# A change to a kernel

A Trainium2 kernel in Tile for eight cores. Each change is traced through the code before it is run; then its result is given, and at the end why.

## The inputs

From the reference program:

~~~python
kernel_name = 'mk_seq_postln_d1_jaxref_r2_a32420'
~~~

The reference program's inputs, by name, type and shape, before any split over the cores:

~~~text
L0_attn_x: bfloat16 [1, 8192, 512]
L0_attn_W_in: bfloat16 [512, 1536]
L0_attn_b_in: bfloat16 [1536]
L0_attn_short_w: bfloat16 [1536, 3]
L0_attn_short_b: bfloat16 [1536]
L0_attn_W1: bfloat16 [3, 64]
L0_attn_b1: bfloat16 [64]
L0_attn_f1: bfloat16 [64]
L0_attn_W2: bfloat16 [64, 64]
L0_attn_b2: bfloat16 [64]
L0_attn_f2: bfloat16 [64]
L0_attn_W3: bfloat16 [64, 512]
L0_attn_b3: bfloat16 [512]
L0_attn_filter_bias: bfloat16 [512]
L0_attn_W_out: bfloat16 [512, 512]
L0_attn_b_out: bfloat16 [512]
L0_ffn_controller: bfloat16 [512, 32, 4]
L0_ffn_f1: bfloat16 [512, 32, 4, 32]
L0_ffn_bias: bfloat16 [32, 4, 32]
L0_ffn_f2: bfloat16 [32, 4, 32, 512]
~~~

## The kernel

This version passes the check below. Lines that stand in the diff are not repeated here, as marked.

~~~python
import math
import numpy as np
import ml_dtypes
from concourse import mybir
import concourse.bass as bass
from concourse.kernels.custom_comms.mesh import tile_mesh_alltoall_device, tile_mesh_allgather_device
L = 8192
N = 2 * L
D = 512
G8 = [list(range(8))]
BF = mybir.dt.bfloat16
F32 = mybir.dt.float32
ACT = mybir.ActivationFunctionType
ALU = mybir.AluOpType
AX = mybir.AxisListType
MAGIC = 12582912.0
def input_shard_spec():
    return {}
def _bf(a):
    return np.ascontiguousarray(a).astype(ml_dtypes.bfloat16)
def _constants():
    n1 = np.arange(64)[:, None]
    k1 = np.arange(64)[None]
    f1 = np.exp(-2j * np.pi * n1 * (k1 + 0.5) / 128)
    F1 = _bf(np.concatenate([f1.real, f1.imag], axis=1))
    n2 = np.arange(128)[:, None, None]
    kk = np.arange(64)[None, :, None]
    k2 = np.arange(128)[None, None]
    g = np.exp(-2j * np.pi * ((n2 * (2 * kk + 1 + 256 * k2)) % (2 * N)) / (2 * N))
    G = _bf(np.stack([g.real, g.imag], axis=2).reshape(128, 64 * 256))
    a = np.arange(128)
    f = np.exp(2j * np.pi * ((a[:, None] * a[None]) % 128) / 128)
    F = _bf(np.concatenate([f.real, f.imag], axis=1))
    k = np.arange(64)[:, None, None]
    t1 = np.arange(128)[None, :, None]
    t2 = np.arange(64)[None, None]
    th = 2 * np.pi * (((t1 + 128 * t2) * (2 * k + 1)) % (2 * N)) / (2 * N)
    H = _bf(np.stack([2.0 / N * np.cos(th), -2.0 / N * np.sin(th)], axis=1).reshape(128, 128 * 64))
    j = (L - 1 - np.arange(L)).astype(np.float32)
    t = (j / np.float32(L - 1)).astype(np.float32)
    ang = (np.float32(2.0 * math.pi) * j / np.float32(L)).astype(np.float32)
    phase = (np.float32(0.0001) * ang).astype(np.float32)
    c = np.cos(phase).astype(np.float32)
    s = (-np.sin(phase)).astype(np.float32)
    def split(v, n):
        out = []
        r = v.astype(np.float32)
        for _ in range(n):
            h = r.astype(ml_dtypes.bfloat16)
            out.append(h)
            r = r - h.astype(np.float32)
        return out
    pe = np.stack(split(t, 3) + split(c, 3) + split(s, 3))
    PE = np.ascontiguousarray(pe.reshape(9, 8, 1024).transpose(1, 0, 2))
    pc = np.zeros((8, 128, 16), np.float32)
    for r in range(8):
        for n in range(8):
            pc[r, :, n] = -t[1024 * r + 128 * n + np.arange(128)]
        pc[r, :, 8] = 0.0 if r == 0 else 1.0
    dmax, dmin = (math.log(0.01) / 0.3, math.log(0.01) / 1.5)
# ... lines 61 to 83 stand in the diff
        cur = [0]
        def at(shape, dt, name, off):
# ... lines 86 to 243 stand in the diff
            nc.tensor.transpose(
                tps[:, 24 + 12 * a : 36 + 12 * a],
                rowW[:].rearrange("m (p a) -> m a p", a=3)[:, a, :],
                ident[0:12, 0:12],
# ... lines 248 to 262 stand in the diff
            for k in range(4):
                nc.tensor.transpose(tp4[:, k, :], xres[:, T, 128 * k : 128 * k + 128], ident)
# ... lines 265 to 301 stand in the diff
                            lhsT=uT[:, m, 128 * n + a : 128 * n + a + 128],
                            rhs=dg[:, 3 * m + a, :],
                            start=False,
                            stop=(ct == 3 and a == 2),
                            skip_group_check=True,
                        )
# ... lines 308 to 405 stand in the diff
                for t in range(8):
                    for q in range(2):
                        t1 = 64 * h + 32 * q + 8 * tb + t
                        nc.tensor.matmul(
                            p[64 * q : 64 * q + 64, t, :], lhsT=C[:, t1, :], rhs=H[:, t1, :], start=True, stop=True
                        )
                dst = Ys[h][:].rearrange("p s (u t) -> p t s u", t=32)[:, 8 * tb : 8 * tb + 8]
                src = p[:].rearrange("p t (s u) -> p t s u", u=8)
                for hh in range(2):
                    tsl = slice(4 * hh, 4 * hh + 4)
                    if hh == 0:
# ... lines 417 to 424 stand in the diff
            nc.vector.bn_stats(st[:], p[:])
            nc.vector.bn_aggr(mv[:], st[:])
            rs = sp.tile([128, 2], F32, name="rs")
            nc.scalar.activation(rs[:, 0:1], mv[:, 1:2], ACT.Sqrt, bias=epst[:])
# ... lines 429 to 446 stand in the diff
                p = ps([128, 512])
                nc.tensor.matmul(p[:], lhsT=ident, rhs=xres[:, T, :], start=True, stop=False)
                nc.tensor.matmul(p[:], lhsT=ones[:], rhs=borow[:], start=False, stop=False)
                for k in range(4):
# ... lines 451 to 467 stand in the diff
                lt[:],
                mx[:].unsqueeze(2).broadcast_to([128, 16, 32]),
                op=ALU.is_equal,
            )
# ... lines 472 to 478 stand in the diff
                banks = [ps([128, 4, 128]) for _ in range(4)]
                for k in range(4):
                    for g in range(4):
                        nc.tensor.matmul(
                            banks[g][:, k, :],
                            lhsT=x1[32 * g : 32 * g + 32, T, 128 * k : 128 * k + 128],
                            rhs=pm[32 * g : 32 * g + 32, t, :],
                            start=True,
                            stop=True,
                            tile_position=(32 * g, 0),
                        )
                for g in range(4):
                    dst = dT[h][:, :, :, 4 * t + g]
                    if g % 2 == 0:
# ... lines 493 to 498 stand in the diff
                    b = 8 * b8 + bb
                    nc.tensor.matmul(
                        p[:, bb], lhsT=fb[:], rhs=ident[0:32, b : b + 1].broadcast_to([32, 64]), start=True, stop=False
                    )
                    for k in range(4):
                        nc.tensor.matmul(
                            p[:, bb],
                            lhsT=f1w[:, k, 128 * b : 128 * b + 128],
                            rhs=dT[h][:, k, 4 * b : 4 * b + 4, :],
                            start=False,
                            stop=k == 3,
                        )
                nc.vector.scalar_tensor_tensor(
# ... lines 512 to 518 stand in the diff
            for c in range(16):
                p = ps([128, 512])
                for bp in range(2):
                    nc.tensor.matmul(
                        p[64 * bp : 64 * bp + 64, :], lhsT=inn[h][:, 2 * c + bp, :], rhs=f2w[:, 2 * c + bp, :], start=True, stop=True
                    )
                st2 = sp.tile([128, 512], BF, name="st2")
                if c % 2 == 0:
                    nc.scalar.copy(st2[:], p[:])
# ... lines 528 to 533 stand in the diff
                for g in range(4):
                    gs = slice(32 * g, 32 * g + 32)
                    nc.tensor.matmul(p[gs, :], lhsT=ident[:, gs], rhs=x1[:, T, :], start=True, stop=False)
                for g in range(4):
                    gs = slice(32 * g, 32 * g + 32)
                    nc.tensor.matmul(
                        p[gs, :],
                        lhsT=pmT[h][:, 128 * t + 32 * g : 128 * t + 32 * g + 32],
                        rhs=int2[h][:, 4 * t + g, :],
                        start=False,
# ... lines 544 to 549 stand in the diff
                og[:, 4 * h : 4 * h + 4, :].rearrange("p t d -> p (t d)"),
                "R p c -> S R p c",
                replica_groups=G8,
            )
            ov = out[0, :, :].rearrange("(r a t h q i) d -> h q a r t i d", r=8, a=2, t=4, h=2, q=2, i=32)
            for t in range(4):
                q, a = t // 2, t % 2
                for r in range(8):
                    (nc.sync if r % 2 == 0 else nc.scalar).dma_start(
# ... lines 559 to 563 stand in the diff
~~~

## The check

Each version is built for the chip and then run in the instruction-level simulator with its race detector on. The run must end, and the outputs must be finite and agree with the reference within bounds. A version can fail by a data race, a semaphore race, a deadlock, NaN or inf, wrong values, a read of memory that it has not written, or a refusal by the build. The simulator fills memory that was never written with NaN and refuses most reads of bytes that still belong to an earlier tile. Tile gives a tile its slot at its first write; tiles of one tag take their slots in the order in which the code first writes them, while other ready work may be reordered; a deadlock over slots is found when the kernel is built. The race detector takes semaphore waits and drains, with what follows from them, as order. Queue order serves between TensorE's matmuls and transposes, except in the row-tile case below; on another engine it does not order a compute instruction's write after an earlier compute instruction's read, whatever the distance. It also counts as data races, when nothing orders them, two engines on one PSUM bank and 32-partition quadrant, reads included; two matmuls from different row tiles of one tiling mode into one bank and quadrant; and two Pool instructions in which different Q7 cores both read or both write the same 16 partitions, the cores being counted from each operand's start partition. A wait on an engine's compute instruction covers its earlier compute instructions. Most reads of SBUF or PSUM bytes last written under another tensor's name are refused, padding included.

## Change 1, to the kernel above

~~~diff
--- before.py
+++ after.py
@@ -61,23 +61,24 @@
     deltas = np.abs(np.linspace(dmax, dmin, D).astype(np.float32)).astype(np.float32)
     DL = np.ascontiguousarray(np.broadcast_to(deltas, (128, D)))
     tie = np.linspace(0.0, 1e-6, 32).astype(np.float32)
-    TIE = np.ascontiguousarray(np.broadcast_to(tie, (128, 32)))
+    TIE = np.broadcast_to(tie, (128, 32))
     ident = np.eye(128)
     bd = (np.arange(128)[:, None] // 32 == (np.arange(64)[None] // 16)).astype(np.float32)
-    IM = _bf(np.concatenate([ident, bd], axis=1))
-    return dict(F1=F1, G=G, F=F, H=H, PE=PE, PC=pc, DL=DL, TIE=TIE, IM=IM)
+    F1p = np.concatenate([F1, np.zeros((64, 128), F1.dtype)], axis=0)
+    CB = np.concatenate([_bf(ident), _bf(bd), F1p, F], axis=1)
+    CF = np.ascontiguousarray(np.concatenate([DL, TIE], axis=1))
+    return dict(CB=CB, CF=CF, G=G, H=H, PE=PE, PC=pc)
 def kernel(tc, ins, outs):
     nc = tc.nc
     out = outs[0]
     cn = {k: nc.inline_tensor(v, "hyc_" + k) for k, v in _constants().items()}
-    i = {k[3:] if False else k: v for k, v in ins.items()}
+    i = ins
     x = i["L0_attn_x"]
     KB = 1024
     with (
         tc.sbuf_pool(name="main", bufs=1) as mp,
         tc.sbuf_pool(name="tmp", bufs=2) as tp,
-        tc.sbuf_pool(name="small", bufs=2) as sp,
-        tc.sbuf_pool(name="sp1", bufs=1) as sp1,
+        tc.sbuf_pool(name="small", bufs=4) as sp,
         tc.psum_pool(name="ps", bufs=8) as pp,
         tc.tile_pool(name="dr", bufs=1, space=bass.MemoryType.DRAM) as dp,
     ):
@@ -86,158 +87,145 @@
             return mp.tile(shape, dt, name=name, offset=int(off))
         def persist(shape, dt, name):
             sz = int(np.prod(shape[1:])) * mybir.dt.size(dt)
-            sz = (sz + 31) // 32 * 32
             t = at(shape, dt, name, cur[0])
-            cur[0] += sz
+            cur[0] += (sz + 31) // 32 * 32
             return t
         def ps(shape, dt=F32):
             return pp.tile(shape, dt, name="ps", tag="ps")
         pid = nc.sync.partition_id()
-        F1 = persist([64, 128], BF, "F1")
-        Fc = persist([128, 256], BF, "Fc")
-        IM = persist([128, 192], BF, "IM")
-        ident = IM[:, 0:128]
-        TIE = persist([128, 32], F32, "TIE")
+        CB = persist([128, 576], BF, "CB")
+        ident = CB[:, 0:128]
+        bdmask = CB[:, 128:192]
+        F1 = CB[0:64, 192:320]
+        Fc = CB[:, 320:576]
+        CF = persist([128, 544], F32, "CF")
+        DL = CF[:, 0:512]
+        TIE = CF[:, 512:544]
         PC = persist([128, 16], F32, "PC")
-        pe = persist([9, 1024], BF, "pe")
         W1e = persist([9, 64], BF, "W1e")
         W2b = persist([64, 64], BF, "W2b")
         W2f = persist([64, 64], F32, "W2f")
         hv = persist([64, 4], BF, "hv")
         hvf = persist([64, 4], F32, "hvf")
-        W3e = persist([65, 512], BF, "W3e")
         rowA = persist([24, 128], BF, "rowA")
         rowW = persist([12, 384], BF, "rowW")
         vec = persist([128, 60], F32, "vec")
-        sbrow = persist([1, 1024], BF, "sbrow")
-        borow = persist([1, 512], BF, "borow")
-        ones = persist([1, 128], BF, "ones")
         fbias = persist([128, 1], BF, "fbias")
         fbiasf = persist([128, 1], F32, "fbiasf")
+        epst = persist([128, 1], F32, "epst")
+        ones = persist([1, 128], BF, "ones")
+        borow = persist([1, 512], BF, "borow")
+        fb = persist([32, 128], BF, "fb")
         ctrl = persist([128, 4, 128], BF, "ctrl")
-        xh = persist([2, 512], BF, "xh")
         xres = persist([128, 8, 512], BF, "xres")
-        x0s = persist([128, 4, 4, 256], BF, "x0s")
         WO = persist([128, 4, 512], BF, "WO")
-        fb = persist([32, 128], BF, "fb")
-        epst = persist([128, 1], F32, "epst")
-        P0 = (cur[0] + 1023) // 1024 * 1024
-        oG = P0
-        oK = oG + 32 * KB
-        o1 = oK + 16 * KB
-        G = at([128, 64, 256], BF, "G", oG)
-        Ks = at([128, 64, 2, 64], BF, "Ks", oK)
-        uT = at([128, 12, 1028], BF, "uT", o1)
-        oxT = o1 + 25 * KB
-        xT = at([128, 4, 1028], BF, "xT", oxT)
-        oW = oxT + 8 * KB + 512
-        Win = at([128, 4, 1536], BF, "Win", oW)
-        odg = oW + 12 * KB
-        dg = at([128, 36, 128], BF, "dg", odg)
-        ovx = odg + 9 * KB
-        kt = at([128, 8, 512], BF, "kt", ovx)
-        oA = ovx + 11 * KB
-        DL = at([128, 512], F32, "DL", oA + 20 * KB)
-        oX = oA + 24 * KB
-        xinK = at([64, 128, 64], BF, "xinK", oX)
-        oEnd = oX + 16 * KB
+        Wx0 = persist([128, 4, 4, 128], BF, "Wx0")
+        dg0 = persist([128, 12, 128], BF, "dg0")
+        rX = cur[0]
+        xT = persist([128, 4, 1028], BF, "xT")
+        cur[0] = (cur[0] + 1023) // 1024 * 1024
+        def region(kb):
+            o = cur[0]
+            cur[0] += int(kb * KB)
+            return o
+        rF = region(32)
+        rG = region(32)
+        rK = region(16)
+        rZ = region(32)
+        rA = region(24)
+        rS = region(17)
+        uT = at([128, 8, 1028], BF, "uT", rF)
+        Wvx = at([128, 4, 1024], BF, "Wvx", rF + 16 * KB + 128)
+        dg = at([128, 24, 128], BF, "dg", rF + 24 * KB + 128)
+        sbrow = at([1, 1024], BF, "sbrow", rF + 30 * KB)
+        G = at([128, 64, 256], BF, "G", rG)
+        xinK = at([64, 128, 64], BF, "xinK", rK)
+        xinX = at([64, 128, 64], BF, "xinX", rZ)
+        kt = at([128, 8, 512], BF, "kt", rZ + 16 * KB)
+        vx = at([128, 8, 512], BF, "vx", rZ + 24 * KB)
+        pe = at([9, 1024], BF, "pe", rA + 16 * KB)
+        W3e = at([65, 512], BF, "W3e", rA + 18 * KB)
+        h2 = at([65, 1024], BF, "h2", rA + 20 * KB)
+        xh = at([2, 512], BF, "xh", rA + 22 * KB)
+        Wst = at([128, 4, 512], BF, "Wst", rS)
         ld = nc.sync.dma_start
+        ld2 = nc.scalar.dma_start
+        W1 = i["L0_attn_W1"]
         ld(out=pe[:], in_=cn["PE"][bass.ds(pid, 1), :, :].rearrange("a k t -> (a k) t"))
-        W1 = i["L0_attn_W1"]
-        for r in range(3):
-            ld(out=W1e[3 * r : 3 * r + 3, :], in_=W1[r : r + 1, :].broadcast_to([3, 64]))
-        ld(out=W2b[:], in_=i["L0_attn_W2"][:, :])
+        ld2(out=W1e[:], in_=W1[:, :].unsqueeze(1).broadcast_to([3, 3, 64]))
         for c, nme in enumerate(("b1", "f1", "b2", "f2")):
-            ld(out=hv[:, c : c + 1], in_=i["L0_attn_" + nme][:].rearrange("(p o) -> p o", o=1))
-        ld(out=PC[:], in_=cn["PC"][bass.ds(pid, 1), :, :].rearrange("a p c -> (a p) c"))
-        ld(out=IM[:], in_=cn["IM"][:, :])
+            ld2(out=hv[:, c : c + 1], in_=i["L0_attn_" + nme][:].rearrange("(p o) -> p o", o=1))
+        ld2(out=W2b[:], in_=i["L0_attn_W2"][:, :])
         xv = x[0, bass.ds(pid * 1024, 1024), :].rearrange(
             "(a t h q i) d -> h q a t i d", a=2, t=4, h=2, q=2, i=32
         )
+        ld2(out=CB[:], in_=cn["CB"][:, :])
         for T in range(8):
             h, q, a = T // 4, (T // 2) % 2, T % 2
-            for t in range(4):
-                nc.sync.dma_start(out=xres[32 * t : 32 * t + 32, T, :], in_=xv[h, q, a, t])
+            ld(out=xres[:, T, :], in_=xv[h, q, a])
+        Wv = i["L0_attn_W_in"]
+        pid7 = (pid + 7) % 8
+        ld(out=xh[:], in_=x[0, bass.ds(pid7 * 1024 + 1022, 2), :])
+        for k in range(4):
+            ld(out=Wvx[:, k, :], in_=Wv[128 * k : 128 * k + 128, 512:1536])
+        ld(out=PC[:], in_=cn["PC"][bass.ds(pid, 1), :, :].rearrange("a p c -> (a p) c"))
+        ld(out=CF[:], in_=cn["CF"][:, :])
         ld(out=W3e[0:64, :], in_=i["L0_attn_W3"][:, :])
         ld(out=W3e[64:65, :], in_=i["L0_attn_b3"][:].rearrange("(o d) -> o d", o=1))
-        ld(out=DL[:], in_=cn["DL"][:, :])
-        Wv = i["L0_attn_W_in"]
-        for k in range(4):
-            nc.scalar.dma_start(out=Win[:, k, :], in_=Wv[128 * k : 128 * k + 128, :])
-        Wx0 = at([128, 4, 4, 128], BF, "Wx0", oEnd)
-        for k in range(4):
-            wsrc = Win[:, k, 0:512].rearrange("p (r m j) -> p m r j", r=8, m=4, j=16)
-            for m in range(4):
-                nc.gpsimd.tensor_copy(Wx0[:, k, m, :].rearrange("p (r j) -> p r j", j=16), wsrc[:, m])
-        pid7 = (pid + 7) % 8
-        ld(out=xh[:], in_=x[0, bass.ds(pid7 * 1024 + 1022, 2), :])
-        def chrows(v, dst, r0):
-            ld(out=dst[r0 + 4 : r0 + 12, 0:128], in_=v[512:1536].rearrange("(m p) -> m p", p=128))
-            for k in range(4):
-                ld(
-                    out=dst[r0 + k : r0 + k + 1, 0:128],
-                    in_=v[0:512].rearrange("(o r k j) -> k o r j", o=1, r=8, k=4, j=16)[k],
-                )
-        chrows(i["L0_attn_b_in"], rowA, 0)
-        chrows(i["L0_attn_short_b"], rowA, 12)
+        def chrows(v, r0):
+            ld(out=rowA[r0 + 4 : r0 + 12, :], in_=v[512:1536].rearrange("(m p) -> m p", p=128))
+            ld(out=rowA[r0 : r0 + 4, :], in_=v[0:512].rearrange("(r k j) -> k r j", r=8, k=4, j=16))
+        chrows(i["L0_attn_b_in"], 0)
+        chrows(i["L0_attn_short_b"], 12)
         sw = i["L0_attn_short_w"]
         ld(out=rowW[4:12, :], in_=sw[512:1536, :].rearrange("(m p) a -> m (p a)", p=128))
-        for k in range(4):
-            ld(
-                out=rowW[k : k + 1, :],
-                in_=sw[0:512, :].rearrange("(o r k j) a -> k o r (j a)", o=1, r=8, k=4, j=16)[k],
-            )
+        ld(out=rowW[0:4, :], in_=sw[0:512, :].rearrange("(r k j) a -> k r (j a)", r=8, k=4, j=16))
         ld(out=sbrow[:], in_=i["L0_attn_short_b"][512:1536].rearrange("(o d) -> o d", o=1))
+        for c in range(4):
+            ld(out=G[:, 16 * c : 16 * c + 16, :], in_=cn["G"][:, 4096 * c : 4096 * c + 4096].rearrange("p (k c) -> p k c", c=256))
+        ld(out=Wst[:], in_=Wv[:, 0:512].rearrange("(k p) c -> p k c", p=128))
         ld(out=borow[:], in_=i["L0_attn_b_out"][:].rearrange("(o d) -> o d", o=1))
         fbv = i["L0_attn_filter_bias"][bass.ds(pid * 64, 64)].rearrange("(p o) -> p o", o=1)
         ld(out=fbias[0:64, :], in_=fbv)
         ld(out=fbias[64:128, :], in_=fbv)
-        ld(out=F1[:], in_=cn["F1"][:, :])
-        for c in range(4):
-            ld(out=G[:, 16 * c : 16 * c + 16, :], in_=cn["G"][:, 4096 * c : 4096 * c + 4096].rearrange("p (k c) -> p k c", c=256))
-        ld(out=Fc[:], in_=cn["F"][:, :])
-        wov = i["L0_attn_W_out"][:, :].rearrange("(r k j) o -> r k j o", r=8, k=4, j=16)
-        for r in range(8):
-            for k in range(4):
-                ld(out=WO[16 * r : 16 * r + 16, k, :], in_=wov[r, k])
+        wov = i["L0_attn_W_out"][:, :].rearrange("(r k j) o -> k r j o", r=8, k=4, j=16)
+        for k in range(4):
+            ld(out=WO[:, k, :], in_=wov[k])
         ld(out=ctrl[:], in_=i["L0_ffn_controller"][:, :, :].rearrange("(k p) e s -> p k (e s)", p=128))
-        ld(out=TIE[:], in_=cn["TIE"][:, :])
         ld(out=fb[:], in_=i["L0_ffn_bias"][:, :, :].rearrange("e s f -> e (s f)"))
         nc.vector.memset(ones[:], 1.0)
+        nc.vector.memset(epst[:], 1e-5)
+        nc.vector.memset(h2[64:65, :], 1.0)
         nc.vector.tensor_copy(W2f[:], W2b[:])
         nc.vector.tensor_copy(hvf[:], hv[:])
-        nc.vector.tensor_scalar(hvf[:, 1:2], hvf[:, 1:2], 1.0 / (2 * math.pi), None, op0=ALU.mult)
-        nc.vector.tensor_scalar(hvf[:, 3:4], hvf[:, 3:4], 1.0 / (2 * math.pi), None, op0=ALU.mult)
-        nc.vector.tensor_tensor(hvf[:, 0:1], hvf[:, 0:1], hvf[:, 1:2], op=ALU.mult)
-        nc.vector.tensor_tensor(hvf[:, 2:3], hvf[:, 2:3], hvf[:, 3:4], op=ALU.mult)
-        h2 = at([65, 1024], BF, "h2", oA + 22 * KB)
-        nc.vector.memset(h2[64:65, :], 1.0)
+        nc.vector.tensor_scalar(hvf[:, 1:4:2], hvf[:, 1:4:2], 1.0 / (2 * math.pi), None, op0=ALU.mult)
+        nc.vector.tensor_tensor(hvf[:, 0:4:2], hvf[:, 0:4:2], hvf[:, 1:4:2], op=ALU.mult)
+        def sin_layer(z, col, c, dst):
+            zf = at([64, 512], F32, "zf%d%d" % (c, col), rA + 2 * KB * c)
+            rd = at([64, 512], F32, "rd%d%d" % (c, col), rA + 4 * KB + 2 * KB * c)
+            nc.vector.tensor_scalar(
+                zf[:], z, hvf[:, col + 1 : col + 2], hvf[:, col : col + 1], op0=ALU.mult, op1=ALU.add
+            )
+            nc.vector.tensor_scalar(rd[:], zf[:], MAGIC, -MAGIC, op0=ALU.add, op1=ALU.add)
+            nc.vector.tensor_tensor(zf[:], zf[:], rd[:], op=ALU.subtract)
+            nc.scalar.activation(dst, zf[:], ACT.Sin, scale=6.2831845)
+        h1 = [at([64, 512], F32, "h1%d" % c, rA + 8 * KB + 2 * KB * c) for c in range(2)]
         for c in range(2):
-            cs = slice(512 * c, 512 * c + 512)
-            def sin_layer(z, col, dst):
-                zf = at([64, 512], F32, "zf%d%d" % (c, col), oA + 2 * KB * c + 8 * KB * (col // 2))
-                rd = at([64, 512], F32, "rd%d%d" % (c, col), oA + 4 * KB + 2 * KB * c + 8 * KB * (col // 2))
-                nc.vector.tensor_scalar(
-                    zf[:], z, hvf[:, col + 1 : col + 2], hvf[:, col : col + 1], op0=ALU.mult, op1=ALU.add
-                )
-                nc.vector.tensor_scalar(rd[:], zf[:], MAGIC, -MAGIC, op0=ALU.add, op1=ALU.add)
-                nc.vector.tensor_tensor(zf[:], zf[:], rd[:], op=ALU.subtract)
-                nc.scalar.activation(dst, zf[:], ACT.Sin, scale=6.2831845)
             z1 = ps([64, 512])
-            nc.tensor.matmul(z1[:], lhsT=W1e[:], rhs=pe[:, cs], start=True, stop=True)
-            h1 = at([64, 512], F32, "h1%d" % c, oA + 16 * KB + 2 * KB * c)
-            sin_layer(z1[:], 0, h1[:])
+            nc.tensor.matmul(z1[:], lhsT=W1e[:], rhs=pe[:, 512 * c : 512 * c + 512], start=True, stop=True)
+            sin_layer(z1[:], 0, c, h1[c][:])
+        for c in range(2):
             z2 = ps([64, 512])
-            nc.tensor.matmul(z2[:], lhsT=W2f[:], rhs=h1[:], start=True, stop=True)
-            sin_layer(z2[:], 2, h2[0:64, cs])
+            nc.tensor.matmul(z2[:], lhsT=W2f[:], rhs=h1[c][:], start=True, stop=True)
+            sin_layer(z2[:], 2, c, h2[0:64, 512 * c : 512 * c + 512])
         for n in range(8):
-            dec = at([128, 512], F32, "dec%d" % n, oA + 2 * KB * n)
-            nc.scalar.activation(dec[:], DL[:], ACT.Exp, scale=PC[:, n : n + 1])
+            dec = at([128, 512], F32, "dec%d" % n, rA + 2 * KB * n)
+            nc.scalar.activation(dec[:], DL, ACT.Exp, scale=PC[:, n : n + 1])
             kp = ps([128, 512])
             nc.tensor.matmul(kp[:], lhsT=h2[:, 128 * n : 128 * n + 128], rhs=W3e[:], start=True, stop=True)
             nc.vector.tensor_tensor(kt[:, n, :], kp[:], dec[:], op=ALU.mult)
         A2A = "R p n (S c) -> S (R n) p c"
-        tile_mesh_einops(tc, xinK[:], kt[:], A2A)
+        exchange(tc, xinK[:], kt[:], A2A)
         tps = ps([128, 64], BF)
         nc.tensor.transpose(tps[:, 0:24], rowA[:], ident[0:24, 0:24])
         for a in range(3):
@@ -248,15 +236,18 @@
             )
         nc.vector.tensor_copy(vec[:], tps[:, 0:60])
         nc.vector.tensor_copy(fbiasf[:], fbias[:])
-        for m in range(12):
+        def diag(m, a):
+            return dg0[:, 3 * m + a, :] if m < 4 else dg[:, 3 * (m - 4) + a, :]
+        for m in range(4, 16):
+            m = m % 12
             for a in range(3):
                 nc.gpsimd.tensor_scalar(
-                    dg[:, 3 * m + a, :], ident, vec[:, 24 + 12 * a + m : 25 + 12 * a + m], None, op0=ALU.mult
+                    diag(m, a), ident, vec[:, 24 + 12 * a + m : 25 + 12 * a + m], None, op0=ALU.mult
                 )
         for k in range(4):
-            hp = ps([128, 8], BF)
-            nc.tensor.transpose(hp[:, 0:2], xh[:, 128 * k : 128 * k + 128], ident[0:2, 0:2])
-            nc.vector.tensor_copy(xT[:, k, 0:2], hp[:, 0:2])
+            wsrc = Wst[:, k, :].rearrange("p (r m j) -> p m r j", r=8, m=4, j=16)
+            for m in range(4):
+                nc.gpsimd.tensor_copy(Wx0[:, k, m, :].rearrange("p (r j) -> p r j", j=16), wsrc[:, m])
         for T in range(8):
             h, q, a = T // 4, (T // 2) % 2, T % 2
             tp4 = ps([128, 4, 128], BF)
@@ -265,37 +256,44 @@
             dst = xT[:, :, 2:1026].rearrange("p k (a t h q i) -> p k a t h q i", a=2, t=4, h=2, q=2, i=32)[:, :, a, :, h, q, :]
             src = tp4[:].rearrange("p k (t i) -> p k t i", i=32)
             for k in range(4):
-                eng = nc.vector if k % 2 == 0 else nc.scalar
-                (nc.vector.tensor_copy if k % 2 == 0 else nc.scalar.copy)(dst[:, k], src[:, k])
+                if k < 2:
+                    nc.vector.tensor_copy(dst[:, k], src[:, k])
+                else:
+                    nc.scalar.copy(dst[:, k], src[:, k])
+        hp = ps([128, 4, 2], BF)
+        for k in range(4):
+            nc.tensor.transpose(hp[:, k, :], xh[:, 128 * k : 128 * k + 128], ident[0:2, 0:2])
+        nc.vector.tensor_copy(xT[:, :, 0:2], hp[:])
         def wcols(m, k):
-            if m < 4:
-                return Wx0[:, k, m, :]
-            return Win[:, k, 128 * m : 128 * m + 128]
-        def u_tile(m):
-            for c in range(2):
-                up = ps([128, 512])
+            return Wx0[:, k, m, :] if m < 4 else Wvx[:, k, 128 * (m - 4) : 128 * (m - 4) + 128]
+        def u_chunk(dst, m, c):
+            up = ps([128, 512])
+            for k in range(4):
+                nc.tensor.matmul(
+                    up[:], lhsT=wcols(m, k), rhs=xT[:, k, 2 + 512 * c : 514 + 512 * c], start=k == 0, stop=k == 3
+                )
+            o = dst[:, 2 + 512 * c : 514 + 512 * c]
+            if m % 3 < 2:
+                nc.scalar.activation(o, up[:], ACT.Identity, bias=vec[:, m : m + 1])
+            else:
+                nc.vector.tensor_scalar(o, up[:], vec[:, m : m + 1], None, op0=ALU.add)
+        def u_halo(dst, ms):
+            p = ps([128, 8, 2])
+            for mi, m in enumerate(ms):
                 for k in range(4):
-                    nc.tensor.matmul(
-                        up[:], lhsT=wcols(m, k), rhs=xT[:, k, 2 + 512 * c : 514 + 512 * c], start=k == 0, stop=k == 3
-                    )
-                nc.scalar.activation(uT[:, m, 2 + 512 * c : 514 + 512 * c], up[:], ACT.Identity, bias=vec[:, m : m + 1])
-            hp = ps([128, 8])
-            for k in range(4):
-                nc.tensor.matmul(hp[:, 0:2], lhsT=wcols(m, k), rhs=xT[:, k, 0:2], start=k == 0, stop=k == 3)
-            nc.vector.tensor_scalar(
-                uT[:, m, 0:2], hp[:, 0:2], vec[:, m : m + 1], PC[:, 8:9], op0=ALU.add, op1=ALU.mult
-            )
-        for m in range(4, 12):
-            u_tile(m)
-        vx = at([128, 8, 512], BF, "vx", ovx)
-        for n in range(8):
+                    nc.tensor.matmul(p[:, mi, :], lhsT=wcols(m, k), rhs=xT[:, k, 0:2], start=k == 0, stop=k == 3)
+            for mi, m in enumerate(ms):
+                nc.vector.tensor_scalar(
+                    dst[:, mi, 0:2], p[:, mi, :], vec[:, m : m + 1], PC[:, 8:9], op0=ALU.add, op1=ALU.mult
+                )
+        def conv_vx(n):
             pv = [ps([128, 512]) for _ in range(2)]
             for s in range(2):
                 nc.tensor.matmul(
                     pv[s][:], lhsT=ones[:], rhs=sbrow[:, 512 * s : 512 * s + 512], start=True, stop=False, skip_group_check=True
                 )
                 for ct in range(4):
-                    m = 4 + 4 * s + ct
+                    m = 4 * s + ct
                     for a in range(3):
                         nc.tensor.matmul(
                             pv[s][:, 128 * ct : 128 * ct + 128],
@@ -308,98 +306,107 @@
             x1s = tp.tile([128, 512], BF, name="x1s")
             nc.scalar.copy(x1s[:], pv[0][:])
             nc.vector.tensor_tensor(vx[:, n, :], pv[1][:], x1s[:], op=ALU.mult)
-        def s1(xin, A):
-            for c4 in range(16):
+        u_halo(uT, range(4, 12))
+        for c in range(2):
+            for m in range(4, 12):
+                u_chunk(uT[:, m - 4, :], m, c)
+            for n in range(4 * c, 4 * c + 4):
+                conv_vx(n)
+        sent = exchange(tc, xinX[:], vx[:], A2A)
+        f1w = at([128, 4, 4096], BF, "f1w", rF)
+        f1v = i["L0_ffn_f1"][:, :, :, :].rearrange("(k p) e s f -> p k (e s f)", p=128)
+        for k in range(4):
+            after(tc, ld(out=f1w[:, k, :], in_=f1v[:, k, :]), sent)
+        def s1(xin, A, hc):
+            for c4 in range(8):
                 p = ps([128, 4, 2, 64])
                 for c in range(4):
-                    nc.tensor.matmul(
-                        p[:, c], lhsT=xin[:, :, 4 * c4 + c], rhs=F1[:], start=True, stop=True
-                    )
+                    nc.tensor.matmul(p[:, c], lhsT=xin[:, :, 32 * hc + 4 * c4 + c], rhs=F1, start=True, stop=True)
                 dst = A[:, :, 1:3, 4 * c4 : 4 * c4 + 4].rearrange("p k r c -> p c r k")
                 for r in range(2):
                     if r == 0:
                         nc.scalar.copy(dst[:, :, r], p[:, :, r])
                     else:
                         nc.vector.tensor_copy(dst[:, :, r], p[:, :, r])
-            for k4 in range(4):
-                ksl = slice(16 * k4, 16 * k4 + 16)
+            for k4 in range(2):
+                ksl = slice(32 * k4, 32 * k4 + 32)
                 nc.vector.tensor_scalar(A[:, ksl, 0, :], A[:, ksl, 2, :], -1.0, None, op0=ALU.mult)
-        def s2(A, k4):
-            p = ps([128, 4, 2, 64])
-            for kk in range(4):
-                k = 4 * k4 + kk
+        def s2(A, k8):
+            p = ps([128, 8, 2, 32])
+            for kk in range(8):
+                k = 8 * k8 + kk
                 nc.tensor.matmul(p[:, kk], lhsT=G[:, k, 0:128], rhs=A[:, k, 1:3, :], start=True, stop=False)
                 nc.tensor.matmul(p[:, kk], lhsT=G[:, k, 128:256], rhs=A[:, k, 0:2, :], start=False, stop=True)
             return p
-        AK = at([128, 64, 3, 64], BF, "AK", oA)
-        s1(xinK, AK)
-        for k4 in range(16):
-            p = s2(AK, k4)
-            ksl = slice(4 * k4, 4 * k4 + 4)
-            nc.scalar.copy(Ks[:, ksl, 0:2, :], p[:])
-        xinX = at([64, 128, 64], BF, "xinX", oX)
-        tile_mesh_einops(tc, xinX[:], vx[:], A2A)
-        for m in range(4):
-            u_tile(m)
-        for c in range(2):
-            for m in range(4):
-                p = ps([128, 512])
-                for a in range(3):
-                    nc.tensor.matmul(
-                        p[:], lhsT=dg[:, 3 * m + a, :], rhs=uT[:, m, 512 * c + a : 512 * c + a + 512], start=a == 0, stop=a == 2
-                    )
-                src = p[:].rearrange("p (t b i) -> p b t i", t=4, b=4, i=32)
-                dst = x0s[:, :, m, 128 * c : 128 * c + 128].rearrange("p b (t i) -> p b t i", i=32)
-                nc.scalar.activation(dst, src, ACT.Identity, bias=vec[:, 12 + m : 13 + m])
-        AXt = at([128, 64, 3, 64], BF, "AX", oA)
-        s1(xinX, AXt)
-        ZA = at([128, 64, 2, 64], BF, "ZA", oW)
-        ZB = at([128, 64, 2, 64], BF, "ZB", oW + 16 * KB)
-        for q8 in range(8):
-            Xq = tp.tile([128, 8, 2, 64], BF, name="Xq")
-            for kk in range(2):
-                p = s2(AXt, 2 * q8 + kk)
-                nc.scalar.copy(Xq[:, 4 * kk : 4 * kk + 4], p[:])
-            ksl = slice(8 * q8, 8 * q8 + 8)
-            P1 = tp.tile([128, 8, 2, 64], BF, name="P1")
-            P2 = tp.tile([128, 8, 2, 64], BF, name="P2")
-            for r in range(2):
-                nc.vector.tensor_tensor(P1[:, :, r], Xq[:, :, r], Ks[:, ksl, 0, :], op=ALU.mult)
-                nc.vector.tensor_tensor(P2[:, :, r], Xq[:, :, r], Ks[:, ksl, 1, :], op=ALU.mult)
-            nc.vector.tensor_tensor(ZA[:, ksl, 0, :], P1[:, :, 0], P2[:, :, 1], op=ALU.subtract)
-            nc.vector.tensor_tensor(ZA[:, ksl, 1, :], P1[:, :, 1], P2[:, :, 0], op=ALU.add)
-            nc.vector.tensor_copy(ZB[:, ksl, 1, :], ZA[:, ksl, 0, :])
-            nc.vector.tensor_scalar(ZB[:, ksl, 0, :], ZA[:, ksl, 1, :], -1.0, None, op0=ALU.mult)
-        H = at([128, 128, 64], BF, "H", o1)
-        ld(out=H[:], in_=cn["H"][:, :].rearrange("p (t u) -> p t u", u=64))
-        f2w = at([128, 32, 512], BF, "f2w", oG)
+        AK = [at([128, 64, 3, 32], BF, "AK%d" % hc, rA + 12 * KB * hc) for hc in range(2)]
+        Ks = [at([128, 64, 2, 32], BF, "Ks%d" % hc, rS + 8 * KB * hc) for hc in range(2)]
+        for hc in range(2):
+            s1(xinK, AK[hc], hc)
+        for hc in range(2):
+            for k8 in range(8):
+                p = s2(AK[hc], k8)
+                ksl = slice(8 * k8, 8 * k8 + 8)
+                if k8 % 2 == 0:
+                    nc.scalar.copy(Ks[hc][:, ksl], p[:])
+                else:
+                    nc.vector.tensor_copy(Ks[hc][:, ksl], p[:])
+        H = at([128, 128, 64], BF, "H", rK)
+        after(tc, ld(out=H[:], in_=cn["H"][:, :].rearrange("p (t u) -> p t u", u=64)), sent)
+        AXt = [at([128, 64, 3, 32], BF, "AX%d" % hc, rA + 12 * KB * hc) for hc in range(2)]
+        ZA = [at([128, 64, 2, 32], BF, "ZA%d" % hc, rZ + 16 * KB * hc) for hc in range(2)]
+        ZB = [at([128, 64, 2, 32], BF, "ZB%d" % hc, rZ + 16 * KB * hc + 8 * KB) for hc in range(2)]
+        C = at([128, 128, 64], BF, "C", rA)
+        def mult(hc):
+            for q in range(4):
+                Xq = tp.tile([128, 16, 2, 32], BF, name="Xq")
+                for kk in range(2):
+                    p = s2(AXt[hc], 2 * q + kk)
+                    nc.scalar.copy(Xq[:, 8 * kk : 8 * kk + 8], p[:])
+                ksl = slice(16 * q, 16 * q + 16)
+                K_, za, zb = Ks[hc], ZA[hc], ZB[hc]
+                P1 = tp.tile([128, 16, 2, 32], BF, name="P1")
+                P2 = tp.tile([128, 16, 2, 32], BF, name="P2")
+                for r in range(2):
+                    nc.vector.tensor_tensor(P1[:, :, r], Xq[:, :, r], K_[:, ksl, 0, :], op=ALU.mult)
+                    nc.vector.tensor_tensor(P2[:, :, r], Xq[:, :, r], K_[:, ksl, 1, :], op=ALU.mult)
+                nc.vector.tensor_tensor(za[:, ksl, 0, :], P1[:, :, 0], P2[:, :, 1], op=ALU.subtract)
+                nc.vector.tensor_tensor(za[:, ksl, 1, :], P1[:, :, 1], P2[:, :, 0], op=ALU.add)
+                nc.gpsimd.tensor_copy(zb[:, ksl, 1, :], za[:, ksl, 0, :])
+                nc.gpsimd.tensor_scalar(zb[:, ksl, 0, :], za[:, ksl, 1, :], -1.0, None, op0=ALU.mult)
+        def s3(hc):
+            for c4 in range(8):
+                p = ps([128, 4, 128])
+                for c in range(4):
+                    ch = 4 * c4 + c
+                    for z, f in ((ZA, 0), (ZB, 128)):
+                        nc.tensor.matmul(
+                            p[:, c],
+                            lhsT=z[hc][:, :, :, ch].rearrange("p k r -> p (k r)"),
+                            rhs=Fc[:, f : f + 128],
+                            start=f == 0,
+                            stop=f > 0,
+                        )
+                dst = C[:, :, 32 * hc + 4 * c4 : 32 * hc + 4 * c4 + 4].rearrange("p t c -> p c t")
+                if c4 % 2 == 0:
+                    nc.scalar.copy(dst, p[:])
+                else:
+                    nc.vector.tensor_copy(dst, p[:])
+        for hc in range(2):
+            s1(xinX, AXt[hc], hc)
+        mult(0)
+        mult(1)
+        s3(0)
+        s3(1)
+        f2w = at([128, 32, 512], BF, "f2w", rG)
         f2v = i["L0_ffn_f2"][:, :, :, :].rearrange("(b e) s f d -> (e s f) b d", b=32)
         for k in range(4):
-            nc.sync.dma_start(out=f2w[:, 8 * k : 8 * k + 8, :], in_=f2v[:, 8 * k : 8 * k + 8, :])
-        C = at([128, 128, 64], BF, "C", oA)
-        for c4 in range(16):
-            p = ps([128, 4, 128])
-            for c in range(4):
-                ch = 4 * c4 + c
-                nc.tensor.matmul(
-                    p[:, c], lhsT=ZA[:, :, :, ch].rearrange("p k r -> p (k r)"), rhs=Fc[:, 0:128], start=True, stop=False
-                )
-                nc.tensor.matmul(
-                    p[:, c], lhsT=ZB[:, :, :, ch].rearrange("p k r -> p (k r)"), rhs=Fc[:, 128:256], start=False, stop=True
-                )
-            dst = C[:, :, 4 * c4 : 4 * c4 + 4].rearrange("p t c -> p c t")
-            nc.scalar.copy(dst[:, 0:2], p[:, 0:2])
-            nc.vector.tensor_copy(dst[:, 2:4], p[:, 2:4])
-        f1w = at([128, 4, 4096], BF, "f1w", oW)
-        f1v = i["L0_ffn_f1"][:, :, :, :].rearrange("(k p) e s f -> p k (e s f)", p=128)
-        for k in range(4):
-            nc.sync.dma_start(out=f1w[:, k, :], in_=f1v[:, k, :])
-        yin = [at([128, 8, 256], BF, "yin%d" % h, oX + 8 * KB + 4 * KB * h) for h in range(2)]
-        Ys = [at([128, 8, 256], BF, "Y%d" % h, oX + 4 * KB * h) for h in range(2)]
-        yg = [at([128, 2, 4, 256], BF, "yg%d" % h, o1 + 16 * KB + 4 * KB * h) for h in range(2)]
-        x1 = xres
-        og = xres
-        gdr = [dp.tile([8, 128, 2048], BF, name="gdr%d" % h) for h in range(2)]
+            ld(out=f2w[:, 8 * k : 8 * k + 8, :], in_=f2v[:, 8 * k : 8 * k + 8, :])
+        Ys = [at([128, 8, 256], BF, "Y%d" % h, rZ + 4 * KB * h) for h in range(2)]
+        yin = [at([128, 8, 256], BF, "yin%d" % h, rZ + 8 * KB + 4 * KB * h) for h in range(2)]
+        yg = [at([128, 2, 4, 256], BF, "yg%d" % h, rZ + 16 * KB + 4 * KB * h) for h in range(2)]
+        x1T = [at([128, 4, 512], BF, "x1T%d" % h, rZ + 24 * KB + 4 * KB * h) for h in range(2)]
+        uT0 = at([128, 4, 1028], BF, "uT0", rS)
+        x0s = [at([128, 2, 4, 256], BF, "x0s%d" % h, rS + 8.25 * KB + 4 * KB * h) for h in range(2)]
         for h in range(2):
             for tb in range(4):
                 p = ps([128, 8, 64])
@@ -417,8 +424,27 @@
                         nc.scalar.activation(dst[:, tsl], src[:, tsl], ACT.Identity, bias=fbiasf[:])
                     else:
                         nc.vector.tensor_scalar(dst[:, tsl], src[:, tsl], fbiasf[:], None, op0=ALU.add)
-            tile_mesh_einops(tc, yin[h][:], Ys[h][:], "R (a j) S c -> S (R j) a c", sizes={"j": 16})
-        nc.vector.memset(epst[:], 1e-5)
+            exchange(tc, yin[h][:], Ys[h][:], "R (a j) S c -> S (R j) a c", sizes={"j": 16})
+        u_halo(uT0, range(4))
+        for c in range(2):
+            for m in range(4):
+                u_chunk(uT0[:, m, :], m, c)
+            for m in range(4):
+                p = ps([128, 512])
+                for a in range(3):
+                    nc.tensor.matmul(
+                        p[:], lhsT=diag(m, a), rhs=uT0[:, m, 512 * c + a : 512 * c + a + 512], start=a == 0, stop=a == 2
+                    )
+                src = p[:].rearrange("p (t b q i) -> p b q t i", t=4, b=2, q=2, i=32)
+                for h in range(2):
+                    dst = x0s[h][:, :, m, 128 * c : 128 * c + 128].rearrange("p q (t i) -> p q t i", i=32)
+                    if h == 0:
+                        nc.scalar.activation(dst, src[:, h], ACT.Identity, bias=vec[:, 12 + m : 13 + m])
+                    else:
+                        nc.vector.tensor_scalar(dst, src[:, h], vec[:, 12 + m : 13 + m], None, op0=ALU.add)
+        x1 = xres
+        og = xres
+        gdr = [dp.tile([8, 128, 2048], BF, name="gdr%d" % h) for h in range(2)]
         def layernorm(p, dst):
             st = sp.tile([128, 6], F32, name="st")
             mv = sp.tile([128, 2], F32, name="mv")
@@ -429,18 +455,20 @@
             nc.vector.reciprocal(rs[:, 0:1], rs[:, 0:1])
             nc.vector.tensor_scalar(rs[:, 1:2], mv[:, 0:1], rs[:, 0:1], -1.0, op0=ALU.mult, op1=ALU.mult)
             nc.scalar.activation(dst, p[:], ACT.Identity, scale=rs[:, 0:1], bias=rs[:, 1:2])
-        x1T = [at([128, 4, 512], BF, "x1T%d" % h, o1 + 24 * KB + 4 * KB * h) for h in range(2)]
-        dT = [at([128, 4, 128, 16], BF, "dT%d" % h, (oK, oA)[h]) for h in range(2)]
-        pmT = [at([128, 512], BF, "pmT%d" % h, oEnd + KB * h) for h in range(2)]
-        inn = [at([128, 32, 64], BF, "inn%d" % h, oA + 16 * KB + 4 * KB * h) for h in range(2)]
-        int2 = [at([128, 16, 512], BF, "int2%d" % h, (o1, oX)[h]) for h in range(2)]
-        for h in range(2):
+        dT = [at([128, 4, 128, 16], BF, "dT%d" % h, (rA, rK)[h]) for h in range(2)]
+        inn = [at([128, 32, 64], BF, "inn%d" % h, rA + 16 * KB + 4 * KB * h) for h in range(2)]
+        int2 = [at([128, 16, 512], BF, "int2%d" % h, (rZ, rS)[h]) for h in range(2)]
+        pmT = [at([128, 512], BF, "pmT%d" % h, rX + KB * h) for h in range(2)]
+        pms = [at([128, 4, 128], BF, "pm%d" % h, rX + 2 * KB + KB * h) for h in range(2)]
+        lts = [at([128, 16, 32], F32, "lt%d" % h, rX + 4 * KB + 2 * KB * h) for h in range(2)]
+        def attn_out(h):
             nc.vector.tensor_tensor(
                 yg[h][:].rearrange("p q k t -> p (q k) t"),
                 yin[h][:],
-                x0s[:, 2 * h : 2 * h + 2].rearrange("p q k t -> p (q k) t"),
+                x0s[h][:].rearrange("p q k t -> p (q k) t"),
                 op=ALU.mult,
             )
+            pt = []
             for t in range(4):
                 T = 4 * h + t
                 q, a = t // 2, t % 2
@@ -451,17 +479,22 @@
                     nc.tensor.matmul(
                         p[:], lhsT=yg[h][:, q, k, 128 * a : 128 * a + 128], rhs=WO[:, k, :], start=False, stop=k == 3
                     )
-                layernorm(p, x1[:, T, :])
+                pt.append(p)
+            for t in range(4):
+                layernorm(pt[t], x1[:, 4 * h + t, :])
+            for t in range(4):
+                T = 4 * h + t
                 tq = ps([128, 4, 128], BF)
                 for k in range(4):
                     nc.tensor.transpose(tq[:, k, :], x1[:, T, 128 * k : 128 * k + 128], ident)
                 nc.vector.tensor_copy(x1T[h][:, :, 128 * t : 128 * t + 128], tq[:])
+        def route(h):
             lp = ps([128, 16, 32])
             for k in range(4):
                 nc.tensor.matmul(lp[:], lhsT=ctrl[:, k, :], rhs=x1T[h][:, k, :], start=k == 0, stop=k == 3)
-            lt = sp1.tile([128, 16, 32], F32, name="lt")
-            mx = tp.tile([128, 16], F32, name="mx")
-            nc.vector.tensor_tensor(lt[:], lp[:], TIE[:].unsqueeze(1).broadcast_to([128, 16, 32]), op=ALU.add)
+            lt = lts[h]
+            mx = sp.tile([128, 16], F32, name="mx")
+            nc.vector.tensor_tensor(lt[:], lp[:], TIE.unsqueeze(1).broadcast_to([128, 16, 32]), op=ALU.add)
             nc.vector.tensor_reduce(mx[:], lt[:], axis=AX.X, op=ALU.max)
             nc.vector.tensor_tensor(
                 pmT[h][:].rearrange("p (g i) -> p g i", i=32),
@@ -472,7 +505,7 @@
             pq = ps([128, 4, 128], BF)
             for t in range(4):
                 nc.tensor.transpose(pq[:, t, :], pmT[h][:, 128 * t : 128 * t + 128], ident)
-            pm = at([128, 4, 128], BF, "pm%d" % h, oEnd + 2 * KB + KB * h)
+            pm = pms[h]
             nc.vector.tensor_copy(pm[:], pq[:])
             for t in range(4):
                 T = 4 * h + t
@@ -493,6 +526,7 @@
                         nc.scalar.copy(dst, banks[g][:])
                     else:
                         nc.vector.tensor_copy(dst, banks[g][:])
+        def experts(h):
             for b8 in range(4):
                 p = ps([128, 8, 64])
                 for bb in range(8):
@@ -512,7 +546,7 @@
                     inn[h][:, 8 * b8 : 8 * b8 + 8, :],
                     p[:],
                     0.0,
-                    IM[:, 128:192].unsqueeze(1).broadcast_to([128, 8, 64]),
+                    bdmask.unsqueeze(1).broadcast_to([128, 8, 64]),
                     op0=ALU.max,
                     op1=ALU.mult,
                 )
@@ -528,6 +562,7 @@
                 else:
                     nc.vector.tensor_copy(st2[:], p[:])
                 nc.sync.dma_start(out=int2[h][8 * c : 8 * c + 8, :, :], in_=st2[:])
+        def combine(h):
             for t in range(4):
                 T = 4 * h + t
                 p = ps([128, 512])
@@ -544,6 +579,7 @@
                         stop=True,
                     )
                 layernorm(p, og[:, T, :])
+        def store(h):
             tile_mesh_allgather_device(
                 tc,
                 gdr[h][:],
@@ -559,5 +595,19 @@
                         out=ov[h, q, a, r],
                         in_=gdr[h][r, :, 512 * t : 512 * t + 512].rearrange("(t i) d -> t i d", i=32),
                     )
-def tile_mesh_einops(tc, dst, src, pattern, sizes=None):
-    tile_mesh_alltoall_device(tc, dst, src, pattern, sizes=sizes, replica_groups=G8)
+        for f in (attn_out, route, experts, combine, store):
+            for h in range(2):
+                f(h)
+def exchange(tc, dst, src, pattern, sizes=None):
+    with tc.collective(replica_groups=G8, shared_outs=[dst], sems=1) as cc:
+        (recv,) = cc.sems
+        inc = cc.remote_dma_broadcast_einops(dst, src, remote_sem=recv, rearrange=pattern, sizes=sizes)
+        cc.wait_inc(recv, inc, acquire=[dst])
+        return cc.last_trigger
+def after(tc, inst, trigger):
+    tc.add_manual_dep(
+        inst.ins,
+        trigger.ins.name,
+        mybir.DependencyInfo(mybir.DependencyClass.Sync, mybir.DependencyReason.DATA),
+        reason="keep the weight load behind the exchange",
+    )
~~~

### Trace

1. The diff, hunk by hunk.
 - `_constants`: F1, F, ident and bd are packed into `CB` [128, 576] BF. DL and TIE are packed into `CF` [128, 544] F32.
 - Pools: `small` goes to bufs=4 and `sp1` goes away.
 - Layout: persistent tiles, then regions rF 32, rG 32, rK 16, rZ 32, rA 24 and rS 17 KB, with tiles placed inside them by `offset=`.
 - Loads: fewer, wider DMAs on sync and scalar. W1e uses a broadcast and xres is loaded 128 partitions at a time.
 - Sine layers, `dec` and `kt` move into rA and rZ. The all-to-all becomes `exchange`.
 - `diag` splits the diagonals into `dg0` (m<4) and `dg` (m 4..11). Wx0 comes from `Wst`, and one PSUM tile holds the halo transposes.
 - The u tiles and the convolution run by chunk. f1w and H loads get `after(...)`.
 - The transform is split into channel halves `hc`, and ZB copies go to Pool.
 - x0s is computed after the Y exchanges. The tail is split into attn_out, route, experts, combine and store.

2. Constants. CB columns are 128+64+128+256 = 576. F1 sits at 192:320 on partitions 0..63, and F at 320:576. All are bf16 and 128 rows high after the padding of F1p. CF is 512+32 = 544 columns. `F1` and `Fc` are now access patterns, and uses such as `rhs=F1` and `Fc[:, f : f + 128]` accept that. This closes.

3. Does the total space fit? Persistent bytes: CB 1152, CF 2176, PC 64, W1e 128, W2b 128, W2f 256, hv 32, hvf 32, rowA 256, rowW 768, vec 256, three tiles of 32, ones 256, borow 1024, fb 256, ctrl 1024, xres 8192, WO 4096, Wx0 4096, dg0 3072. That puts rX at 27360. xT takes 8224, reaching 35584, rounded to 35840. Regions add 153 KB = 156672, giving 192512. The tmp pool is (1024+3*2048)*2 = 14336. The small pool is (64+32+32+32+1024)*4 = 4736. The sum is 211584, against about 208 KiB in the Trainium skill's SBUF page. On this sum it fits by about 1,200 bytes, counting the pool tiles that are printed.

4. Region rF is laid out in bytes from its start.
 - `uT` [128, 8, 1028]: 0 to 16448.
 - `Wvx` at 16 KB+128 = 16512, 8192 long, to 24704.
 - `dg` at 24 KB+128 = 24704, 24*128*2 = 6144 long, to 30848.
 - `sbrow` at 30 KB = 30720, 2048 long, to 32768.
 `dg` and `sbrow` share bytes 30720..30847. The 128-byte shift was carried into Wvx and dg but not into sbrow. Both tiles include partition 0, so these are the same physical bytes: `dg[0, 23, 64:128]` and `sbrow[0, 0:64]`.

5. Are the two lifetimes disjoint, as other overlaps here are? The writer of sbrow is `ld(out=sbrow[:], ...)` in the load section, which needs no earlier result. The writer of dg is `nc.gpsimd.tensor_scalar(diag(m, a), ...)` in the loop `for m in range(4, 16)`. Its first trip, m=4 a=0, writes slot 0, a middle trip m=8 a=0 slot 12, and m=11 a=2 slot 23. It needs `vec`, from the rowA and rowW transposes.
 The readers are both in `conv_vx`: `lhsT=ones[:], rhs=sbrow[:, 512 * s : 512 * s + 512]` opens each group, and `rhs=dg[:, 3 * m + a, :]` follows, with m = 4*s+ct from 0 to 7. For n=0, s=0 reads sbrow 0:512 (the shared bytes) and dg slots 0..11. s=1 reads dg slots 12..23, slot 23 included. n=7 reads sbrow and dg again. Both tiles must therefore be live together across all eight calls.

6. Can slot assignment satisfy that? sbrow takes its bytes at its DMA. It is released after its last reader, the sbrow matmul of n=7. dg asks for its bytes at its first write (m=4, a=0) and covers bytes sbrow still holds, so that Pool write waits for sbrow's release. The n=0 matmuls wait for dg, and the n=7 sbrow matmul cannot release until it has run on the same tensor queue, behind n=0's dg matmuls. The cycle is: dg write, sbrow release, conv_vx(7), conv_vx(0), dg write.
 Would the opposite order help? If dg took the bytes first, the sbrow load would wait for dg's release after conv_vx(7), whose group opens with the sbrow read. That is also a cycle.

7. If addresses were merely ordered and not owned, the alternative would be a read of sbrow[0:64] after dg slot 23 was written over it. That would be a read of another tile's bytes, not a clean result. The off-diagonal values there are zeros, so the short-filter bias would be lost. No path leaves both contents intact.

8. Other reuses by place, briefly.
 - rA: `dec` covers 0..16 KB after zf, rd and h1. pe is at 16..18, W3e 18..19, h2 20..22 and xh 22..23, all disjoint while live. AK1 at 12..24 KB is written after xh is transposed.
 - rZ: xinX is 0..16, kt 16..24 and vx 24..32. ZA0 and ZB0 replace xinX only after both `s1(xinX, ...)` calls.
 - rS: uT0 ends at 8224, below x0s at 8448, and x0s1 ends at 16640, inside 17 KB. int2[1] follows attn_out's last x0s read.
 - rX: pmT, pms and lts end at 8192, inside xT's 8224, and come after the last u_chunk.
 These close.

9. PSUM shapes: `[128, 8, 2, 32]` and `[128, 4, 2, 64]` F32 are exactly 2 KiB. attn_out holds four `pt` tiles of eight, and tq follows the layernorms, so slots suffice. The Pool ZB copies read and write SBUF only, which is legal since the Trainium skill's PSUM page bars GpSimd only from PSUM.

10. Weighing: the certain fault is the 128-byte overlap of dg and sbrow, simultaneously live. It is met at slot assignment during the build, before any value is computed. The forecast is a deadlock over slots; a refused read of foreign bytes is the less likely form.

Verdict before the run: it deadlocks (chance of passing: 4 in 100).

### Result

The version deadlocked.

~~~text
concourse.bass_interp.DeadlockException: Deadlock detected!
Tile dg_135 (needed by I-286, InstTensorScalarPtr from kernel.py::244) is waiting for a slot of tag 'offset=60544 bytes=6144 bufs=1 align_bytes=32' of pool 'main' (bufs=1); live tiles on the bytes of that tag's free slots: sbrow_136.
Tile f2w_1879 (needed by I-1880, InstDMACopy from kernel.py::403) is waiting for a slot of tag 'offset=68608 bytes=32768 bufs=1 align_bytes=32' of pool 'main' (bufs=1); all of that tag's slots are held by G_137.
Tile ps_629 (needed by I-630, InstMatmult from kernel.py::272) is waiting for a slot of tag 'ps' (without tag= or offset=, a tile's tag is its name) of pool 'ps' (bufs=8); all of that tag's slots are held by ps_505, ps_506, ps_536, ps_537, ps_567, ps_568, ps_598, ps_599.
If the tiles on a line above must be live at the same time, raise bufs= for their tag or give some of them another tag.
If tiles on the same bytes must be live at the same time, give one of them other bytes, for example with offset= or a larger ring window.
Core 0, ins I-508, InstMatmult from kernel.py::298 deadlocked waiting for instruction I-286, InstTensorScalarPtr from kernel.py::244 to complete in instruction I-508
Core 0, ins I-509, InstMatmult from kernel.py::298 deadlocked waiting for instruction I-287, InstTensorScalarPtr from kernel.py::244 to complete in instruction I-509
Core 0, ins I-509, InstMatmult from kernel.py::298 deadlocked waiting for instruction I-508, InstMatmult from kernel.py::298 to start in instruction I-509
Core 0, ins I-510, InstMatmult from kernel.py::298 deadlocked waiting for instruction I-509, InstMatmult from kernel.py::298 to start in instruction I-510
Core 0, ins I-512, InstMatmult from kernel.py::298 deadlocked waiting for instruction I-511, InstMat
~~~

## Trying a fix

Steps 4 to 6 found it: `dg_135` (6144 bytes at 60544) waits on `sbrow_136`; the `ps` and `f2w_1879` waits follow. The message is cut. The four tiles need 32832 of rF's 32768 bytes, so `sbrow` must leave rF; rS is free above `Wst` until `Ks`.

~~~diff
--- before.py
+++ after.py
@@ -138,5 +138,5 @@
         Wvx = at([128, 4, 1024], BF, "Wvx", rF + 16 * KB + 128)
         dg = at([128, 24, 128], BF, "dg", rF + 24 * KB + 128)
-        sbrow = at([1, 1024], BF, "sbrow", rF + 30 * KB)
+        sbrow = at([1, 1024], BF, "sbrow", rS + 4 * KB)
         G = at([128, 64, 256], BF, "G", rG)
         xinK = at([64, 128, 64], BF, "xinK", rK)
~~~

`sbrow` now takes bytes 4096 to 6143 of rS, directly above the 4096-byte `Wst`, and `dg` has its bytes alone. `Ks0` covers both but is first written after `conv_vx(7)`, so its wait runs forward in program order. The total space does not change. The remaining risk is a second fault behind the deadlock, in the exchanges, the manual dependencies or the tail, none of which has yet run to its end. Chance of passing: 77 in 100.

The patched version passed the check.

The run shows that moving `sbrow` out of rF is enough and that the bytes above `Wst` are free for it; it was not run on a chip. The sentence that `sbrow` must leave rF is too strong: the byte count asks only that one of the four tiles leave or that rF grow. The patch cures the fault. `Ks0` now also waits for the last `sbrow` read, but its `ps` tiles come after those of `conv_vx(7)` anyway. Above the diff, "the `ps` and `f2w_1879` waits follow" is false for `ps`: the filled `ps` pool is a link of the cycle.

## Why change 1 failed

The rule, printed in the message, is that tiles on the same bytes which must be live together need other bytes. In the kernel before the change `sbrow` was a `persist` tile with bytes of its own.

The cycle closes through PSUM. Tiles of tag `ps` are first written in code order. Four `conv_vx` calls hold two slots each, all eight, and cannot finish without `dg`. The second `u_chunk` round and `conv_vx(7)`, whose `sbrow` read would release the shared bytes, stand behind them.

On a chip. The build stops while the instructions are being ordered, so no program exists and nothing reaches a chip.

The trace in hindsight. Step 6 decided it, on the byte counts of step 4 and the lifetimes of step 5. Recounting gives 30848 for the end of `dg`, 30720 for the start of `sbrow` and 211584 for the space total, which the patched version keeps. With rF at 35840, `dg` begins at 60544, the offset the message prints.

One reason in step 6 is false: queue order is not what holds the `sbrow` matmul of n=7 back. The first write of an s=1 tile such as `ps_506` is an `sbrow` matmul that the code writes after I-508, yet that tile already holds its slot while I-508 waits, so the opening matmuls were moved ahead of the `dg` matmuls.

The result settles the doubt between steps 6 and 7: bytes are owned until release, so the build stopped, and no foreign bytes were read. It also shows which order occurred, `sbrow` first and `dg` waiting. The trace did not mention the filled `ps` pool, the link that step 6 needed.

To carry over. When a change packs tiles into a region by hand-written offsets, add up start and length in bytes for each neighbour, above all where one shift such as `+ 128` is carried into some offsets and not the next. Where two ranges overlap, check whether both tiles must be live at the same time, as they must here because every `conv_vx` call reads both and the eight `ps` slots hold only four calls.
